# Rescheduling of the attention lead-in: Q/K transposes, modulation columns, filler matmuls and the first query-block transpose across TensorE, ScalarE, VectorE and GpSimd

A Trainium2 kernel in raw Bass, reviewed for correctness before it was run.

## The reference

~~~python
import numpy as np
import jax
import jax.numpy as jnp
def _softmax(x, axis=-1):
    return jax.nn.softmax(x, axis=axis)
def _gelu(x):
    return jax.nn.gelu(x, approximate=True)
def _silu(x):
    return jax.nn.silu(x)
def _sigmoid(x):
    return jax.nn.sigmoid(x)
def _layernorm(x, axis=-1, eps=1e-05):
    m = jnp.mean(x, axis=axis, keepdims=True)
    v = jnp.var(x, axis=axis, keepdims=True)
    return (x - m) / jnp.sqrt(v + eps)
def _scatter_add(tgt, idx, src, axis=0):
    return tgt.at[idx].add(src)
def _segment_sum(src, seg, n):
    return jax.ops.segment_sum(src, seg, n)
kernel_name = 'mk_adaln_d1_jaxref_r8_90346e'
def setup_inputs(seed: int=0):
    np.random.seed(seed)
    _w = jnp.asarray
    def _L0_attn_setup():
        import jax, jax.numpy as jnp
        import numpy as np
        HIDDEN = 256
        N_HEADS = 16
        N_KV_HEADS = 4
        HEAD_DIM = HIDDEN // N_HEADS
        ROPE_THETA = 10000.0
        B, S = (1, 256)
        def _apply_rope(x, position_ids, theta=ROPE_THETA):
            b, s, h, hd = x.shape
            dim_half = hd // 2
            inv_freq = 1.0 / theta ** (jnp.arange(0, dim_half, 2, dtype=jnp.float32) / dim_half)
            freqs = position_ids[:, :, None].astype(jnp.float32) * inv_freq[None, None, :]
            cos = jnp.cos(freqs)[:, :, None, :]
            sin = jnp.sin(freqs)[:, :, None, :]
            x_rot = x[..., :dim_half].reshape(b, s, h, dim_half // 2, 2)
            x0, x1 = (x_rot[..., 0], x_rot[..., 1])
            rotated = jnp.stack([x0 * cos - x1 * sin, x0 * sin + x1 * cos], axis=-1)
            rotated = rotated.reshape(b, s, h, dim_half)
            return jnp.concatenate([rotated, x[..., dim_half:]], axis=-1)
        key = jax.random.key(seed)
        k0, k1, k2, k3, k4 = jax.random.split(key, 5)
        std = 0.02
        return {'hidden_states': jax.random.normal(k0, (B, S, HIDDEN), dtype=jnp.float32), 'Wq': jax.random.normal(k1, (HIDDEN, N_HEADS * HEAD_DIM), dtype=jnp.float32) * std, 'Wk': jax.random.normal(k2, (HIDDEN, N_KV_HEADS * HEAD_DIM), dtype=jnp.float32) * std, 'Wv': jax.random.normal(k3, (HIDDEN, N_KV_HEADS * HEAD_DIM), dtype=jnp.float32) * std, 'Wo': jax.random.normal(k4, (HIDDEN, HIDDEN), dtype=jnp.float32) * std}
    _L0_attn_in = _L0_attn_setup()
    def _L0_ffn_setup():
        import jax, jax.numpy as jnp
        import numpy as np
        TOP_K = 4
        key = jax.random.key(seed)
        ks = jax.random.split(key, 8)
        B, S, H = (1, 128, 256)
        E, I = (60, 176)
        I_SH = 704
        s = 0.02
        return {'hidden_states': jax.random.normal(ks[0], (B, S, H), jnp.float32), 'gate_w': jax.random.normal(ks[1], (E, H), jnp.float32) * s, 'shared_gate_w': jax.random.normal(ks[2], (1, H), jnp.float32) * s, 'w13': jax.random.normal(ks[3], (E, 2 * I, H), jnp.float32) * s, 'w2': jax.random.normal(ks[4], (E, H, I), jnp.float32) * s, 'se_gate_up_w': jax.random.normal(ks[5], (2 * I_SH, H), jnp.float32) * s, 'se_down_w': jax.random.normal(ks[6], (H, I_SH), jnp.float32) * s}
    _L0_ffn_in = _L0_ffn_setup()
    _L0_c = _w((lambda *s: np.random.randn(*s).astype(np.float32) * 0.05)(1, 256))
    _L0_wmod = _w((lambda *s: np.random.randn(*s).astype(np.float32) * 0.05)(256, 6 * 256) * 256 ** (-0.5))
    _d = {'L0_attn_hidden_states': _L0_attn_in['hidden_states'], 'L0_attn_Wq': _L0_attn_in['Wq'], 'L0_attn_Wk': _L0_attn_in['Wk'], 'L0_attn_Wv': _L0_attn_in['Wv'], 'L0_attn_Wo': _L0_attn_in['Wo'], 'L0_ffn_gate_w': _L0_ffn_in['gate_w'], 'L0_ffn_shared_gate_w': _L0_ffn_in['shared_gate_w'], 'L0_ffn_w13': _L0_ffn_in['w13'], 'L0_ffn_w2': _L0_ffn_in['w2'], 'L0_ffn_se_gate_up_w': _L0_ffn_in['se_gate_up_w'], 'L0_ffn_se_down_w': _L0_ffn_in['se_down_w'], 'L0_c': _L0_c, 'L0_wmod': _L0_wmod}
    _x0 = _d['L0_attn_hidden_states']
    _d['L0_attn_hidden_states'] = jax.random.normal(jax.random.fold_in(jax.random.key(seed), 1), (1, 1024, 256), dtype=_x0.dtype)
    del _x0
    return _d
def reference(L0_attn_hidden_states, L0_attn_Wq, L0_attn_Wk, L0_attn_Wv, L0_attn_Wo, L0_ffn_gate_w, L0_ffn_shared_gate_w, L0_ffn_w13, L0_ffn_w2, L0_ffn_se_gate_up_w, L0_ffn_se_down_w, L0_c, L0_wmod):
    def _L0_attn_ref(hidden_states, Wq, Wk, Wv, Wo):
        import jax, jax.numpy as jnp
        import numpy as np
        HIDDEN = 256
        N_HEADS = 16
        N_KV_HEADS = 4
        HEAD_DIM = HIDDEN // N_HEADS
        ROPE_THETA = 10000.0
        B, S = (1, 256)
        def _apply_rope(x, position_ids, theta=ROPE_THETA):
            b, s, h, hd = x.shape
            dim_half = hd // 2
            inv_freq = 1.0 / theta ** (jnp.arange(0, dim_half, 2, dtype=jnp.float32) / dim_half)
            freqs = position_ids[:, :, None].astype(jnp.float32) * inv_freq[None, None, :]
            cos = jnp.cos(freqs)[:, :, None, :]
            sin = jnp.sin(freqs)[:, :, None, :]
            x_rot = x[..., :dim_half].reshape(b, s, h, dim_half // 2, 2)
            x0, x1 = (x_rot[..., 0], x_rot[..., 1])
            rotated = jnp.stack([x0 * cos - x1 * sin, x0 * sin + x1 * cos], axis=-1)
            rotated = rotated.reshape(b, s, h, dim_half)
            return jnp.concatenate([rotated, x[..., dim_half:]], axis=-1)
        b, s, _ = hidden_states.shape
        groups = N_HEADS // N_KV_HEADS
        q = (hidden_states @ Wq).reshape(b, s, N_HEADS, HEAD_DIM)
        k = (hidden_states @ Wk).reshape(b, s, N_KV_HEADS, HEAD_DIM)
        v = (hidden_states @ Wv).reshape(b, s, N_KV_HEADS, HEAD_DIM)
        position_ids = jnp.broadcast_to(jnp.arange(s)[None, :], (b, s))
        q = _apply_rope(q, position_ids)
        k = _apply_rope(k, position_ids)
        if groups > 1:
            k = jnp.repeat(k, groups, axis=2)
            v = jnp.repeat(v, groups, axis=2)
        scale = 1.0 / jnp.sqrt(jnp.float32(HEAD_DIM))
        scores = jnp.einsum('bshd,bthd->bhst', q, k) * scale
        attn = jax.nn.softmax(scores, axis=-1)
        out = jnp.einsum('bhst,bthd->bshd', attn, v)
        out = out.reshape(b, s, HIDDEN)
        return out @ Wo
    def _L0_ffn_ref(hidden_states, gate_w, shared_gate_w, w13, w2, se_gate_up_w, se_down_w):
        import jax, jax.numpy as jnp
        import numpy as np
        TOP_K = 4
        orig_shape = hidden_states.shape
        E, H = gate_w.shape
        I = w2.shape[2]
        x = hidden_states.reshape(-1, H)
        M = x.shape[0]
        gu = x @ se_gate_up_w.T
        I_sh = se_down_w.shape[1]
        shared = jax.nn.silu(gu[:, :I_sh]) * gu[:, I_sh:] @ se_down_w.T
        shared = shared * jax.nn.sigmoid(x @ shared_gate_w.T)
        logits = x @ gate_w.T
        probs = jax.nn.softmax(logits.astype(jnp.float32), axis=-1)
        weights, sel = jax.lax.top_k(probs, TOP_K)
        cw = jnp.zeros((M, E), jnp.float32).at[jnp.arange(M)[:, None], sel].add(weights)
        def step(acc, ews):
            w13_e, w2_e, cw_e = ews
            gu_e = x @ w13_e.T
            h = jax.nn.silu(gu_e[:, :I]) * gu_e[:, I:]
            return (acc + cw_e[:, None] * (h @ w2_e.T), None)
        sparse, _ = jax.lax.scan(step, jnp.zeros((M, H), jnp.float32), (w13, w2, cw.T))
        return (shared + sparse).reshape(orig_shape)
    x = L0_attn_hidden_states
    mod = (_silu(L0_c) @ L0_wmod).reshape(L0_c.shape[0], 6, 1, -1)
    sa, ca, ga, sb, cb, gb = (mod[:, 0], mod[:, 1], mod[:, 2], mod[:, 3], mod[:, 4], mod[:, 5])
    ga = (2 * (ga >= 0) - 1) * jnp.maximum(jnp.abs(ga), 0.25)
    gb = (2 * (gb >= 0) - 1) * jnp.maximum(jnp.abs(gb), 0.25)
    h = _layernorm(x, axis=-1) * (1 + ca) + sa
    x = x + ga * _L0_attn_ref(h, L0_attn_Wq, L0_attn_Wk, L0_attn_Wv, L0_attn_Wo)
    h = _layernorm(x, axis=-1) * (1 + cb) + sb
    x = x + gb * _L0_ffn_ref(h, L0_ffn_gate_w, L0_ffn_shared_gate_w, L0_ffn_w13, L0_ffn_w2, L0_ffn_se_gate_up_w, L0_ffn_se_down_w)
    return x
_drawn_inputs = setup_inputs
def setup_inputs(seed=0):
    import zlib
    import numpy as np
    out = dict(_drawn_inputs(seed))
    spreads = {}
    factors = {'L0_attn_Wq': 8.0,
     'L0_attn_Wk': 8.0,
     'L0_attn_Wv': 8.0,
     'L0_attn_Wo': 8.0,
     'L0_ffn_gate_w': 8.0,
     'L0_ffn_shared_gate_w': 8.0,
     'L0_ffn_w13': 8.0,
     'L0_ffn_w2': 8.0,
     'L0_ffn_se_gate_up_w': 8.0,
     'L0_ffn_se_down_w': 8.0,
     'L0_c': 8.0,
     'L0_wmod': 8.0}
    for name, (base, spread) in spreads.items():
        noise = np.random.default_rng([zlib.crc32(name.encode()), seed]).standard_normal(out[name].shape)
        drawn = base * np.exp(spread * noise) if base else spread * noise
        out[name] = jnp.asarray(drawn.astype(out[name].dtype))
    for name, factor in factors.items():
        out[name] = (out[name] * factor).astype(out[name].dtype)
    return out
~~~

## The kernel before

This version passed the check below.

Parts that the change does not touch are left out, as marked.

~~~python
import concourse.bass as bass
from concourse import mybir
from contextlib import ExitStack
FULL = 30
def blocks_of(full, experts):
    shared = (experts - full) // 2
    alone, halved = full // 2, shared // 2
    pairs = alone + halved
    blocks, one, two = [], 0, full
    for q in range(pairs):
        if ((q + 1) * halved + pairs // 4) // pairs > (q * halved + pairs // 4) // pairs:
            blocks += [[two, two + 1], [two + 2, two + 3]]
            two += 4
        else:
            blocks += [[one], [one + 1]]
            one += 2
    return blocks + [[r, r + 1] for r in range(two, experts, 2)] + [[r] for r in range(one, full)]
def adaln_layer(nc, x_in, cos_in, sin_in, c_in, wmod_in, wqkv_in, wo_in, wr_in, segu_in, sedn_in,
                w_in, plan_in, h2rows, ychoice, out):
    f32, bf16, i32, u32 = mybir.dt.float32, mybir.dt.bfloat16, mybir.dt.int32, mybir.dt.uint32
    ALU, ACT, AX = mybir.AluOpType, mybir.ActivationFunctionType, mybir.AxisListType
    S, D = x_in.shape
    P = 128
    NT, NC = S // P, D // P
    HD, NH, NG = 16, 16, 4
    HP = 32
    AR = 4 * HD
    BM = 2 * HD
    BR = BM + 2
    NP = NH // 2
    QKV = (NH + 2 * NG) * HD
    NE, TOPK = 60, 4
    I = (w_in.shape[2] - D - D // 2) // (2 * NC)
    I13 = 2 * I
    OWN = 112
    REST = I - OWN
    OWN_AT = (0, I + REST)
    HALF = P // 2
    W_OWN, W_REST = NC * I13, NC * I13 + D
    WL = W_REST + D // 2
    ISH = segu_in.shape[1] // 2
    SHH = ISH // 2
    NSC = (ISH + P - 1) // P
    SLAST = ISH - (NSC - 1) * P
    MAXOV = 33
    HOLDS = blocks_of(FULL, NE)
    SPARE = len(HOLDS)
    NBLK = SPARE + 1
    LOADS = [r for held in HOLDS for r in held]
    BLOCK_OF = [b for b, held in enumerate(HOLDS) for r in held]
    EPS = 1e-5
    RING = 10
    BUFS = RING
    XBUFS, FIRST = 2 * RING, RING
    U = 2 * NG
    LEAD = NT + 2
    STEPS = U * NT
    Q_FILL, O_FILL = [4 * NT + 3], []
    fills = 4 * LEAD + 1
    for n in range(STEPS):
        half = 2 * (n + LEAD < STEPS)
        fills += half
        if n % NT == 1 and n > NT:
            fills += 1
            O_FILL.append(fills)
        if n % NT == NT - 2 and n < STEPS - 2:
            fills += 1
            Q_FILL.append(fills)
        fills += half
    EARLY = NT - 3
    WARM = 16
    AT_BANK, WO_BANK, H2_BANK, LG_BANK, LAST_BANK = (5, 7, 5, 4), (5, 7, 5, 4), (4, 5, 5, 4), (7, 6), 4
    NB = SPARE + MAXOV
    LATE = SPARE % BUFS
    LATE_X = SPARE % XBUFS
    NBP = -(-NB // BUFS) * BUFS
    BY_ACT = (2, 3, 4, 5)
    LAST_OUT = (0, 1, 2, 3, 4, 5, 6, 7)
    ctx = ExitStack()
    with ctx:
        def sb(name, shape, dt=f32):
            return ctx.enter_context(nc.sbuf_tensor(name, shape, dt))
        def ps(name, shape):
            return ctx.enter_context(nc.psum_tensor(name, shape, f32))
        def sem(name):
            return ctx.enter_context(nc.semaphore(name))
        x = sb("x", [P, NT, D])
        xh = sb("xh", [P, NT, D])
        hT = sb("hT", [P, NC, S])
        qkv = sb("qkv", [P, NT, QKV])
        QS = sb("QS", [P, 3 * 4 * 512 * 2], bf16)
        QT = sb("QT", [P, NP, S], bf16)
        QSB = sb("QSB", [P, NT, NH, AR], bf16)
        QTB = sb("QTB", [P, 2, 2, 512], bf16)
        KT = sb("KT", [P, NG, S], bf16)
        negm = sb("negm", [P, 2, 4, 4])
        SC = sb("SC", [P, 2048])
        VA = sb("VA", [P, NT, NG, HP])
        QSA = QS[:, 0:NT * NH * BM].rearrange("p (t h c) -> p t h c", t=NT, h=NH)
        QSf = QS[:, :].bitcast(f32)
        PT = [QSf[:, 2048 * b:2048 * b + 2048].rearrange("p (j q) -> p j q", j=4) for b in range(3)]
        OT = sb("OT", [P, 512])
        MOD = sb("MOD", [P, 2, D])
# ... lines 104 to 144 left out
        KSA = SC[:, :].bitcast(bf16)[:, 0:NT * NG * 3 * HD].rearrange("p (t g c) -> p t g c", t=NT, g=NG)
        KSB = QS[:, NT * NH * AR:NT * NH * AR + NT * NG * AR].rearrange("p (t g c) -> p t g c", t=NT, g=NG)
# ... lines 147 to 156 left out
        AT = qkv[:, :, :].rearrange("p t n -> p (t n)")[:, 0:NT * D].rearrange("p (t n) -> p t n", t=NT)
        KTB = xh[:, :, :].rearrange("p t n -> p (t n)").bitcast(bf16).rearrange("p (g s) -> p g s", g=NG)
# ... lines 159 to 162 left out
        PR = QSBf[:, 0:2 * TOPK * NE].rearrange("p (b k e) -> p b k e", b=2, k=TOPK)
# ... lines 164 to 174 left out
        XG = carve(P, D, RING) + [qkvf[:, D * b:D * b + D] for b in range(XBUFS - RING)]
        XGT = carve(P, D, 2)
        YS = carve(P, D, 4) + [xhf[:, D * b:D * b + D] for b in range(BUFS - 4)]
        HS, HST = carve(P, 2 * I, 2), carve(P, 4 * P, 2)
        SL = [OT[:, I * b:I * b + I] for b in range(2)]
# ... lines 180 to 192 left out
        YG = [ringf[:, TOPK * D * t:TOPK * D * (t + 1)].rearrange("p (k n) -> p k n", k=TOPK) for t in range(NT)]
        EP = [ps(f"EP{p}", [P, 2, 512]) for p in range(2)]
        M2 = ps("M2", [P, 2, 512])
        PM = ps("PM", [P, 2, 512])
        BANK = [EP[0][:, 0], EP[0][:, 1], EP[1][:, 0], EP[1][:, 1], M2[:, 0], M2[:, 1], PM[:, 0], PM[:, 1]]
        PV = BANK[6]
        YP = [PM[:, :, P * i:P * i + P] for i in range(2)]
        MR = [BANK[4], BANK[5], BANK[7]]
        ld_x, ld_c, ld_rope, ld_mod = [sem("ld_x0"), sem("ld_x1")], sem("ld_c"), sem("ld_rope"), [sem("ld_mod0"), sem("ld_mod1")]
        ld_qkv, ld_wo, ld_wr, ld_sh = sem("ld_qkv"), sem("ld_wo"), sem("ld_wr"), sem("ld_sh")
        ld_w = [sem(f"ld_w{r}") for r in range(RING)]
        ld_plan, s_plan, s_count, s_look, s_route, m_rest = (sem(n) for n in ("ld_plan", "s_plan", "s_count", "s_look", "s_route", "m_rest"))
        s_eq, s_one, s_lo, s_hi, s_cells, s_read, s_tab = (sem(n) for n in ("s_eq", "s_one", "s_lo", "s_hi", "s_cells", "s_read", "s_tab"))
        h2_st, s_zero, m_next, s_over = sem("h2_st"), sem("s_zero"), sem("m_next"), sem("s_over")
        s_ident, s_const, s_iota, s_pad, s_rstd, s_va = (sem(n) for n in ("s_ident", "s_const", "s_iota", "s_pad", "s_rstd", "s_va"))
        s_ec, s_crep, s_mod, s_modev, s_modc, s_mod1 = (sem(n) for n in ("s_ec", "s_crep", "s_mod", "s_modev", "s_modc", "s_mod1"))
        s_var, s_h, s_tr, s_trev = (sem(n) for n in ("s_var", "s_h", "s_tr", "s_trev"))
        s_qkv, s_qkvev, s_rope, s_split, s_qs = (sem(n) for n in ("s_qkv", "s_qkvev", "s_rope", "s_split", "s_qs"))
        s_kb, s_qb, s_neg, s_negh, s_div, s_rsum, s_minus1 = (sem(n) for n in ("s_kb", "s_qb", "s_neg", "s_negh", "s_div", "s_rsum", "s_minus1"))
        s_qk, s_qkA, s_turn, s_k1, s_ropes = (sem(n) for n in ("s_qk", "s_qkA", "s_turn", "s_k1", "s_ropes"))
        s_k0 = sem("s_k0")
        m_fill, m_free, a_free, s_negm = sem("m_fill"), sem("m_free"), sem("a_free"), sem("s_negm")
        e_fill, e_done, pv_step = sem("e_fill"), sem("e_done"), sem("pv_step")
        s_at, s_atev, s_wog, s_ao, s_x1 = (sem(n) for n in ("s_at", "s_atev", "s_wog", "s_ao", "s_x1"))
        s_var2, s_h2, s_tr2, s_tr2ev = (sem(n) for n in ("s_var2", "s_h2", "s_tr2", "s_tr2ev"))
        s_lg, s_ld, s_pe, s_mask, s_weight = (sem(n) for n in ("s_lg", "s_ld", "s_pe", "s_mask", "s_weight"))
        s_gate, s_up, s_silu, s_shh, s_shtr, s_shT, s_dn, s_sh = (sem(n) for n in ("s_gate", "s_up", "s_silu", "s_shh", "s_shtr", "s_shT", "s_dn", "s_sh"))
        xg_ld, y_st = [sem(f"xg_ld{b}") for b in range(XBUFS)], [sem(f"y_st{b}") for b in range(BUFS)]
        m_xt, m_xtev, m_gu, m_silu, m_h, m_ht, m_htev, m_y, m_yev = (sem(f"m_{n}") for n in ("xt", "xtev", "gu", "silu", "h", "ht", "htev", "y", "yev"))
        o_ld = sem("o_ld")
        s_yg = [sem(f"s_yg{t}") for t in range(NT)]
        s_fin, out_st, dv, s_gated, s_weighted = sem("s_fin"), sem("out_st"), sem("dv"), sem("s_gated"), sem("s_weighted")
        block = ctx.enter_context(nc.Block())
        def q_unit(n):
            return n % NG, n // NG
        QK = [(0, "K", 0, 0), (0, "Q", 0, 0), (0, "Q", 0, 2), (0, "K", 0, 2), (0, "Q", 0, 4), (0, "Q", 0, 6),
              (1, "K", 0, 0), (1, "K", 0, 2), (0, "K", 1, 0), (0, "K", 1, 2), (1, "K", 1, 0), (1, "K", 1, 2),
              (1, "Q", 0, 0), (1, "Q", 0, 2), (1, "Q", 0, 4), (1, "Q", 0, 6)]
        QK_COUNT, MOD_AT = (6, 6, 8, 8, 10, 12, 12, 16, 16, 16), (1, 1, 3, 3, 5, 6, 8, 8)
        def max_part(k):
            u, i = divmod(k, NT)
            return u, i % 4, i // 4
        tt1 = slice(NT // 2, NT)
        q1 = qkv[:, tt1, 0:NH * HD].rearrange("p t (h d) -> p t h d", d=HD)
        HALVES = [slice(NT // 2 * h, NT // 2 * (h + 1)) for h in range(2)]
        def q_part(tt, i):
            return QSA[:, tt, :, HD * i:HD * i + HD]
        def k_part(buf, tt, i):
            return buf[:, tt, :, HD * i:HD * i + HD]
        def residual(tt, n):
            return qkv[:, tt, n * HD:(NH if n == 0 else NH + NG) * HD].rearrange("p t (h d) -> p t h d", d=HD)
        def rope_parts(tt, lo=0, hi=NH + NG):
            h, n = tt.start // 4, tt.stop - tt.start
            pr = qkv[:, tt, 0:(NH + NG) * HD].rearrange("p t (h i two) -> p t h i two", h=NH + NG, two=2)[:, :, lo:hi]
            cs = [w[:, tt, :].unsqueeze(2).to_broadcast([P, n, hi - lo, 4]) for w in (cosr, sinr)]
            R = [rt[h][:, k, tt.start - 4 * h:tt.stop - 4 * h].rearrange("p t (h i) -> p t h i", i=4)[:, :, lo:hi] for k in range(4)]
            return pr[:, :, :, 0:4, 0], pr[:, :, :, 0:4, 1], cs, R
        def qk_evac(item, bank):
            h, kind, part, j = item
            dst = QT if kind == "Q" else (KT, KTB)[part]
            return (dst[:, j:j + 2, 512 * h:512 * h + 512],
                    bank.bitcast(bf16).rearrange("p (j s) -> p j s", j=2))
        @block.sync
        def _(sp):
            wm = wmod_in.rearrange("(c p) n -> p c n", p=P)
            for h in range(2):
                sp.dma_start(x[:, 4 * h:4 * h + 4, :],
                             x_in[512 * h:512 * h + 512, :].rearrange("(t p) d -> p t d", p=P)).then_inc(ld_x[h], 16)
                if h == 0:
                    sp.dma_start(ccol[:, 0, :], c_in).then_inc(ld_c, 16)
                    sp.dma_start(wmod[:, :, 0:2 * D], wm[:, :, 0:2 * D]).then_inc(ld_mod[0], 16)
            sp.dma_start(wqkv[:, :, :], wqkv_in.rearrange("(c p) n -> p c n", p=P)).then_inc(ld_qkv, 16)
            sp.dma_start(cosr[:, :, :], cos_in).then_inc(ld_rope, 16)
            sp.dma_start(sinr[:, :, :], sin_in).then_inc(ld_rope, 16)
# ... lines 267 to 296 left out
            for b in range(BUFS):
                if b != LATE:
                    sp.wait_ge(y_st[b], 16 * len(range(b, NBLK, BUFS)))
            sp.wait_ge(y_st[LATE], nov * 16 + 16 * (SPARE // BUFS))
            for t in range(NT):
# ... lines 302 to 307 left out
        def _(pool):
# ... lines 309 to 322 left out
            for h in range(2):
                pool.wait_ge(s_const, 3)
                pool.wait_ge(s_var, h + 1)
                pool.tensor_tensor(rstd[:, 4 * h:4 * h + 4], veps[:, 4 * h:4 * h + 4], mhalf[:, 0:4], ALU.pow).then_inc(s_rstd, 1)
            def parts_of_k_in_B(h):
                tt = HALVES[h]
                pool.wait_ge(s_split, 4)
# ... lines 330 to 343 left out
            def divide(u):
                g, qh = q_unit(u)
                o = OT[:, :].rearrange("p (t j c) -> p t j c", t=4, j=4)
                pool.wait_ge(s_minus1, 1)
                pool.wait_ge(a_free, 2 * u + 3)
                if u < U - 2:
                    pool.tensor_tensor(rsum[:, u % 2], o[:, :, :, HD], minus1[:, 0:16].rearrange("p (t j) -> p t j", t=4), ALU.pow).then_inc(s_rsum, 1)
                pool.wait_ge(s_rsum, u + 1)
                pool.tensor_tensor(AT[:, 4 * qh:4 * qh + 4, 4 * HD * g:4 * HD * (g + 1)].rearrange("p t (j d) -> p t j d", j=4),
                                   o[:, :, :, 0:HD], rsum[:, u % 2].unsqueeze(3).to_broadcast([P, 4, 4, HD]), ALU.mult).then_inc(s_div, 1)
            pool.wait_ge(ld_rope, 32)
            pool.wait_ge(s_qkvev, NT)
            turned = [0]
            def then(ins):
                turned[0] += 1
                ins.then_inc(s_turn, 1)
                pool.wait_ge(s_turn, turned[0])
            def turn_half_1(lo, hi):
                a, b, cs, R = rope_parts(HALVES[1], lo, hi)
                pool.tensor_tensor(R[0], a, cs[0], ALU.mult)
                pool.tensor_tensor(R[1], b, cs[1], ALU.mult)
                pool.tensor_tensor(R[2], a, cs[1], ALU.mult)
                then(pool.tensor_tensor(R[3], b, cs[0], ALU.mult))
                pool.tensor_tensor(a, R[0], R[1], ALU.subtract)
                return pool.tensor_tensor(b, R[2], R[3], ALU.add)
            then(turn_half_1(NH, NH + NG))
            k1 = residual(HALVES[1], NH)
            pool.tensor_copy(k_part(KSA, HALVES[1], 0), k1).then_inc(s_k1, 1)
            pool.wait_ge(s_k1, 1)
            pool.tensor_tensor(k1, k1, k_part(KSA, HALVES[1], 0), ALU.subtract).then_inc(s_k1, 1)
            pool.wait_ge(s_k1, 2)
            pool.tensor_copy(k_part(KSA, HALVES[1], 2), k_part(KSA, HALVES[1], 0))
            pool.tensor_copy(k_part(KSA, HALVES[1], 1), k1).then_inc(s_k1, 1)
            turn_half_1(0, NH).then_inc(s_ropes, 1)
            parts_of_k_in_B(0)
            parts_of_k_in_B(1)
            pool.wait_ge(s_qs, 1)
            pool.tensor_tensor(q1, q1, q_part(HALVES[1], 0), ALU.subtract).then_inc(s_qs, 1)
            pool.wait_ge(s_split, 4)
            parts_of_q_in_B(0)
            pool.wait_ge(s_qs, 3)
            parts_of_q_in_B(1)
            minus_max(0)
            for h in range(2):
                tt = slice(4 * h, 4 * h + 4)
                pool.tensor_copy(VA[:, tt, :, 0:HD],
                                 qkv[:, tt, (NH + NG) * HD:].rearrange("p t (g d) -> p t g d", g=NG)).then_inc(s_va, 1)
            pool.memset(zero[:, :], 0).then_inc(s_zero, 1)
            pool.affine_select(out=upper[:, :], in_=onesb[:, :], compare_op=ALU.is_gt, fill=0.0,
                               base=0, pattern=[[1, P]], channel_multiplier=-1).then_inc(s_const, 1)
            numbers = small[:, 4 * P:5 * P + 1].bitcast(i32)
            pool.iota(numbers, pattern=[[1, P + 1]], base=0, channel_multiplier=0).then_inc(s_iota, 1)
            pool.wait_ge(s_iota, 1)
            pool.tensor_copy(iotaf[:, :], numbers).then_inc(s_iota, 1)
            pool.wait_ge(s_iota, 2)
            pool.iota(numbers[:, 0:1], pattern=[[0, 1]], base=1, channel_multiplier=1).then_inc(s_iota, 1)
            pool.wait_ge(s_iota, 3)
            pool.tensor_copy(one_up[:, :], numbers[:, 0:1]).then_inc(s_iota, 1)
            pool.wait_ge(s_iota, 4)
            pool.iota(numbers[:, 0:NBP].rearrange("p (a b) -> p a b", b=BUFS), pattern=[[0, NBP // BUFS], [P, BUFS]],
                      base=S * TOPK, channel_multiplier=1).then_inc(s_iota, 1)
            pool.wait_ge(s_iota, 5)
            pool.tensor_copy(apart[:, :], numbers[:, 0:NBP]).then_inc(s_iota, 1)
            pool.tensor_copy(iotab[:, :], iotaf[:, :]).then_inc(s_iota, 1)
            for u in range(U - 1):
                minus_max(u + 1)
                divide(u)
            for h in range(2):
                tt = slice(4 * h, 4 * h + 4)
                pool.wait_ge(s_var2, h + 1)
                pool.tensor_tensor(rstd[:, tt], veps[:, tt], mhalf[:, 0:4], ALU.pow).then_inc(s_rstd, 1)
                if h == 0:
                    pool.wait_ge(ld_sh, 48)
                    pool.wait_ge(s_wog, 2)
# ... lines 418 to 460 left out
        def _(act):
# ... lines 462 to 466 left out
                                               bank.rearrange("p (t c n) -> p t c n", t=2, c=NC)[:, :, c, :], ACT.Identity,
                                               scale=modc[:, k + 1, c:c + 1], bias=modc[:, k, c:c + 1])
                return ins
            act.wait_ge(s_modc, 1)
            def rows_T1(tp):
                act.wait_ge(s_tr, tp + 1)
                modulated(hT, BANK[3 + tp], tp, 0).then_inc(s_trev, 1)
            def qk(n):
                act.wait_ge(s_qk, n + 1)
                dst, src = qk_evac(QK[n], BANK[n % 4])
                nc.scalar.activation(dst, src, ACT.Copy).then_inc(s_qkA, 1)
            rows_T1(0)
            rows_T1(1)
            for t in range(NT):
                if t == 4:
                    rows_T1(2)
                    rows_T1(3)
                if t == 7:
                    qk(1)
                act.wait_ge(s_qkv, t + 1)
                nc.scalar.activation(qkv[:, t, :], BANK[(7 + t) % 8][:, 0:QKV], ACT.Copy).then_inc(s_qkvev, 1)
            def later_mod(b):
                act.wait_ge(s_mod, b + 2)
                if b == 0:
                    ins = nc.scalar.activation(MOD[:, :, :], BANK[6].rearrange("p (b n) -> p b n", b=2), ACT.Copy)
                else:
                    ins = nc.scalar.activation(modc[:, 3:5, :], BANK[6][:, 2 * NC:4 * NC].rearrange("p (k c) -> p k c", k=2), ACT.Copy)
                ins.then_inc(s_modev, 1)
            for n in range(2, 6):
                qk(n)
            qk(6)
            qk(7)
            act.wait_ge(s_ropes, 1)
            nc.scalar.activation(q_part(HALVES[1], 0), q1, ACT.Copy).then_inc(s_qs, 1)
            later_mod(0)
            for n in range(8, 12):
                qk(n)
            act.wait_ge(s_qs, 2)
            nc.scalar.activation(q_part(HALVES[1], 1), q1, ACT.Copy).then_inc(s_qs, 1)
            for n in range(12, len(QK)):
                qk(n)
            def take_B(u):
                act.wait_ge(m_fill, Q_FILL[u])
                src = MR[(Q_FILL[u] - 1) % 3].bitcast(bf16).rearrange("p (j s) -> p j s", j=2)
                nc.scalar.activation(QTB[0:AR + BR, u % 2], src[0:AR + BR], ACT.Copy).then_inc(a_free, 1)
            def take_output(u):
                act.wait_ge(m_fill, O_FILL[u])
                nc.scalar.activation(OT[:, :], MR[(O_FILL[u] - 1) % 3], ACT.Copy).then_inc(a_free, 1)
            def take_sums(u):
                act.wait_ge(pv_step, NT * (u + 1))
                if u:
                    act.wait_ge(s_div, u)
                nc.scalar.activation(OT[:, :], PV, ACT.Copy).then_inc(s_atev, 1)
            def attention_T(tp):
                act.wait_ge(s_at, tp + 1)
                for c in range(NC):
                    ins = nc.scalar.activation(hT[:, c, 256 * tp:256 * tp + 256].rearrange("p (t n) -> p t n", t=2),
                                               BANK[AT_BANK[tp]].rearrange("p (t c n) -> p t c n", t=2, c=NC)[:, :, c, :], ACT.Copy)
                ins.then_inc(s_trev, 1)
            def rows_T2(tp):
                act.wait_ge(s_tr2, tp + 1)
                modulated(h2T, BANK[H2_BANK[tp]], tp, 3).then_inc(s_tr2ev, 1)
            def router_exp(h):
                act.wait_ge(s_ld, h + 1)
                tt = slice(4 * h, 4 * h + 4)
                nc.scalar.activation(probs[:, tt, :], probs[:, tt, :], ACT.Exp).then_inc(s_pe, 1)
            take_B(0)
            later_mod(1)
            for n in range(STEPS):
                u, s = divmod(n, NT)
                if s == NT - 1 and n < STEPS - 1:
                    take_B(u + 1)
                if s == 2 and u:
                    take_output(u - 1)
                for p in range(2):
                    act.wait_ge(e_fill, 2 * n + p + 1)
                    if n >= 3 and p == 0:
                        act.wait_ge(pv_step, n - 2)
                    nc.scalar.activation(PT[n % 3][:, 2 * p:2 * p + 2, :], EP[p][:, :, :], ACT.Exp, scale=HD ** -0.5).then_inc(e_done, 1)
                if s == 0 and u:
                    take_sums(u - 1)
                if n in (STEPS - 10, STEPS - 9):
                    attention_T(n - STEPS + 10)
            act.wait_ge(s_mod1, 1)
            rows_T2(0)
            take_sums(U - 1)
            rows_T2(1)
            attention_T(2)
            attention_T(3)
            router_exp(0)
            def shared_evac(t):
                act.wait_ge(s_shtr, t + 1)
                if 0 < t < NT - 1:
                    act.wait_ge(s_dn, t)
                nc.scalar.activation(shT_of[t][:, 0:4, :], BANK[4].rearrange("p (c n) -> p c n", c=4), ACT.Copy)
                nc.scalar.activation(shT_of[t][:, 4:6, :], BANK[5][:, 0:2 * P].rearrange("p (c n) -> p c n", c=2), ACT.Copy).then_inc(s_shT, 1)
            def shared_silu(t):
                act.wait_ge(s_gate, t + 1)
                if t:
                    act.wait_ge(s_shh, t)
                nc.scalar.activation(shg.rearrange("p (a n) -> p a n", a=2), EP[0][:, :, 0:SHH], ACT.Silu).then_inc(s_silu, 1)
            shared_silu(0)
            rows_T2(2)
# ... lines 570 to 625 left out
        def _(dve):
# ... lines 627 to 684 left out
                for src, high, mid in which:
                    ins = nc.vector.tensor_copy(mid, src)
                ins.then_inc(s_split, 1)
            dve.wait_ge(s_qk, 1)
            dst, src = qk_evac(QK[0], BANK[0])
            nc.vector.tensor_copy(dst, src).then_inc(s_k0, 1)
            ring, taken = [0], [0]
            def take():
                ring[0] += 1
                taken[0] += 1
                dve.wait_ge(m_fill, ring[0])
                return MR[(ring[0] - 1) % 3]
            def row_max(k, heads):
                u, q, c = max_part(k)
                if k % NT == 0 and u >= 2:
                    dve.wait_ge(s_neg, u - 1)
                for j in heads:
                    src = take()
                    nc.vector.tensor_reduce(out=mx[:, u % 2, q, j, c:c + 1], in_=src, axis=AX.X, op=ALU.max).then_inc(m_free, 1)
                if k % NT == NT - 1 and heads[0] == 0:
                    minus_max(u)
            def minus_max(u):
                dve.wait_ge(m_free, 4 * NT * (u + 1))
                if u >= 2:
                    dve.wait_ge(s_negm, u - 1)
                nc.vector.tensor_reduce(out=negm[:, u % 2], in_=mx[:, u % 2], axis=AX.X, op=ALU.max, negate=True).then_inc(s_neg, 1)
            def take_output():
                g, qh = q_unit(U - 1)
                take()
                o = BANK[LAST_BANK].rearrange("p (t j c) -> p t j c", t=4, j=4)
                then(nc.vector.reciprocal(rsum[:, 0], o[:, :, :, HD]))
                nc.vector.tensor_tensor(AT[:, 4 * qh:4 * qh + 4, 4 * HD * g:4 * HD * (g + 1)].rearrange("p t (j d) -> p t j d", j=4),
                                        o[:, :, :, 0:HD], rsum[:, 0].unsqueeze(3).to_broadcast([P, 4, 4, HD]), ALU.mult).then_inc(m_free, 1)
            for k in range(LEAD):
                row_max(k, (2, 3))
                if k == NT:
                    ring[0] += 1
                row_max(k, (0, 1))
            for n in range(STEPS):
                k = n + LEAD
                if k < STEPS:
                    row_max(k, (2, 3))
                if n % NT == 1 and n > NT:
                    ring[0] += 1
                if n % NT == NT - 2 and n < STEPS - 2:
                    ring[0] += 1
                if k < STEPS:
                    row_max(k, (0, 1))
            dve.wait_ge(s_modev, 2)
            nc.vector.tensor_scalar(modc[:, 4, :], modc[:, 4, :], 1.0, None, ALU.add).then_inc(s_mod1, 1)
            for k in range(2):
                g0 = gtmp[:, 0, :]
                g1 = gtmp[:, 1, :]
                nc.vector.tensor_scalar(g0, MOD[:, k, :], 0.0, 2.0, ALU.is_ge, ALU.mult)
                then(nc.vector.scalar_tensor_tensor(out=g1, in0=MOD[:, k, :], scalar=-1.0, in1=MOD[:, k, :], op0=ALU.mult, op1=ALU.max))
                then(nc.vector.tensor_scalar(g1, g1, 0.25, None, ALU.max))
                ins = nc.vector.scalar_tensor_tensor(out=MOD[:, k, :], in0=g0, scalar=-1.0, in1=g1, op0=ALU.add, op1=ALU.mult)
                if k == 1:
                    ins.then_inc(s_wog, 1)
                    dve.wait_ge(s_wog, 2)
                else:
                    then(ins)
                    dve.wait_ge(ld_wo, 16)
                    nc.vector.tensor_tensor(wo[:, :, :], wo[:, :, :], MOD[:, 0:1, :].to_broadcast([P, NC, D]), ALU.mult).then_inc(s_wog, 1)
            dve.wait_ge(a_free, 2 * U - 1)
            nc.vector.reciprocal(rsum[:, U % 2], OT[:, :].rearrange("p (t j c) -> p t j c", t=4, j=4)[:, :, :, HD]).then_inc(s_rsum, 1)
            def second_norm(h):
                for tp in (2 * h, 2 * h + 1):
                    dve.wait_ge(s_ao, tp + 1)
                    nc.vector.tensor_tensor(x[:, 2 * tp:2 * tp + 2, :], x[:, 2 * tp:2 * tp + 2, :],
                                            BANK[WO_BANK[tp]].rearrange("p (t n) -> p t n", t=2), ALU.add).then_inc(s_x1, 1)
                    dve.wait_ge(s_x1, tp + 1)
                    for t in (2 * tp, 2 * tp + 1):
# ... lines 758 to 919 left out
            def hidden_T(p1, b, experts=2):
                dve.wait_ge(m_ht, p1)
                H = BANK[4 + b]
# ... lines 923 to 1000 left out
        def _(pe):
            mm, tr = nc.tensor.matmul, nc.tensor.transpose
            I_ = ident[:, :]
# ... lines 1004 to 1020 left out
            pe.wait_ge(ld_mod[0], 16)
            def keep_busy(n, bank=BANK[7]):
                for _ in range(n):
                    mm(bank[:, P:4 * P].rearrange("p (a n) -> p a n", a=3), onesb[:, :], onesb[:, :].unsqueeze(1).to_broadcast([P, 3, P]), start=True, stop=True)
            for m in range(2):
                for d in range(NC):
                    ins = mod_columns(0, BANK[0], ((m, d),))
                    if (m, d) != (1, NC - 1):
                        keep_busy(1)
            ins.then_inc(s_mod, 1)
            keep_busy(4)
            pe.wait_ge(s_ident, 2)
            def rows_T1(tp):
# ... lines 1034 to 1036 left out
            rows_T1(1)
            keep_busy(3)
            pe.wait_ge(ld_qkv, 16)
            pe.wait_ge(s_modc, 1)
            def later_mod(i):
                if i == 0:
                    pe.wait_ge(ld_mod[1], 16)
                    pe.wait_ge(s_qkvev, NT)
                if i == 4:
                    pe.wait_ge(s_modev, 1)
                if i < 4:
                    b, c = divmod(i, NC)
# ... lines 1049 to 1054 left out
            def transpose_qk(item, bank, done):
# ... lines 1056 to 1061 left out
                for i in range(2):
                    for t in range(4):
# ... lines 1064 to 1068 left out
                        else:
                            parts = [KSB[:, 4 * h + t, j + i, :]] * 2
                        n = P // len(parts)
                        for m, src in enumerate(parts):
                            ins = tr(b[n * m:n * m + n, o:o + P], src, identb[:, :])
                ins.then_inc(done, 1)
            def transpose_later(n):
                if n >= 5:
                    pe.wait_ge(s_qkA, n - 4)
                elif n == 4:
                    pe.wait_ge(s_k0, 1)
                transpose_qk(QK[n], BANK[n % 4], s_qk)
            for t in range(NT):
                if t == 4:
# ... lines 1083 to 1094 left out
            pe.wait_ge(s_k0, 1)
            pe.wait_ge(s_qkA, 1)
            pe.wait_ge(s_pad, 3)
            took = []
            def fill(taker):
                n = len(took)
                took.append(taker)
                if n >= 3:
# ... lines 1103 to 1111 left out
            def transpose_B(u):
                g, qh = q_unit(u)
                pe.wait_ge(s_qb, qh + 1)
                pe.wait_ge(s_negm, u + 1)
                b = fill(a_free).bitcast(bf16)
                for j in range(2):
                    for t in range(4):
# ... lines 1119 to 1122 left out
            def transpose_output(u):
                pe.wait_ge(s_atev, u + 1)
                b = fill(a_free if u < U - 1 else m_free)
                if u == U - 1:
                    b = BANK[LAST_BANK]
# ... lines 1128 to 1130 left out
                ins.then_inc(m_fill, 1)
            def scores(n, p):
                u, tt = divmod(n, NT)
                g, qh = q_unit(u)
# ... lines 1135 to 1140 left out
                for i in range(2):
                    rows = slice(AR * i, AR * i + BR)
                    ins = mm(EP[p][:, i, :], KTB[rows, g, keys], QTB[rows, u % 2, p, :], start=False, stop=True)
                ins.then_inc(e_fill, 1)
            def output(n):
                u, tt = divmod(n, NT)
                g, qh = q_unit(u)
                pe.wait_ge(e_done, 2 * n + 2)
                if tt == 0 and u:
                    pe.wait_ge(s_atev, u)
                for j in range(4):
                    ins = mm(PV[HP * j:HP * j + HP, :], VA[:, tt, g, :], PT[n % 3][:, j, :], start=tt == 0, stop=tt == NT - 1)
                ins.then_inc(pv_step, 1)
            def attention_T(tp):
                transpose_tiles(AT, BANK[AT_BANK[tp]], tp).then_inc(s_at, 1)
            def project(tp, tiles=(0, 1)):
                pe.wait_ge(s_wog, 1)
                pe.wait_ge(s_trev, NT // 2 + tp + 1)
                for t in tiles:
                    for c in range(NC):
                        ins = mm(BANK[WO_BANK[tp]][:, t * D:(t + 1) * D], hT[:, c, (2 * tp + t) * P:(2 * tp + t + 1) * P],
                                 wo[:, c, :], start=c == 0, stop=c == NC - 1)
                if t == 1:
                    ins.then_inc(s_ao, 1)
            def rows_T2(tp):
                pe.wait_ge(s_h2, tp // 2 + 1)
                transpose_tiles(AT, BANK[H2_BANK[tp]], tp).then_inc(s_tr2, 1)
            for k in range(LEAD):
                if k == NT // 2:
                    pe.wait_ge(s_qkA, QK.index((1, "K", 0, 0)))
                first, last = (QK_COUNT[k - 1] if k else 2), QK_COUNT[k]
                scores_for_max(k, (2, 3))
                mods = [i for i, at in enumerate(MOD_AT) if at == k]
                for i in mods[:1]:
                    later_mod(i)
                if k in (5, 6, 8):
                    keep_busy(3, BANK[6])
                if k == NT:
                    transpose_B(0)
                for n in range(first, (first + last + 1) // 2):
                    transpose_later(n)
                if k == LEAD - 1:
                    pe.wait_ge(s_qkA, len(QK) - 1)
                    pe.wait_ge(a_free, 1)
                    scores(0, 0)
                    scores(0, 1)
                scores_for_max(k, (0, 1))
                for n in range((first + last + 1) // 2, last):
                    transpose_later(n)
                for i in mods[1:]:
                    later_mod(i)
                if k in (5, 6):
                    keep_busy(3, BANK[6])
                if k == LEAD - 1:
                    pe.wait_ge(s_modev, 2)
                    keep_busy(6, BANK[6])
            pe.wait_ge(s_va, 4)
            pe.wait_ge(s_modev, 2)
            for n in range(STEPS):
                k = n + LEAD
                u = n // NT
                if n:
                    if n % NT == 0:
                        pe.wait_ge(a_free, 2 * u)
                    scores(n, 0)
                    scores(n, 1)
                if k < STEPS:
                    scores_for_max(k, (2, 3))
                if n:
                    output(n - 1)
                if n % NT == 1 and n > NT:
                    transpose_output(u - 1)
                if n % NT == NT - 2 and n < STEPS - 2:
                    transpose_B(u + 1)
                if k < STEPS:
                    scores_for_max(k, (0, 1))
                if n == STEPS - 10:
                    pe.wait_ge(m_free, took.count(m_free))
                    pe.wait_ge(s_div, U // 2)
                    attention_T(0)
                if n == STEPS - 9:
                    pe.wait_ge(a_free, took.count(a_free))
                    attention_T(1)
                if n in (STEPS - 8, STEPS - 7):
                    project(0, (n - STEPS + 8,))
                if n in (STEPS - 6, STEPS - 5):
                    project(1, (n - STEPS + 6,))
                if n == STEPS - 1:
                    pe.wait_ge(a_free, took.count(a_free))
                    rows_T2(0)
                    rows_T2(1)
# ... lines 1232 to 1356 left out
            def lanes_of(e):
                held = [k for k in range(NE) if BLOCK_OF[k] == e] if e < SPARE else [NE]
                n = P // len(held)
                return [(k % RING, k // RING + 1, n * i, n) for i, k in enumerate(held)]
            alone = [(0, 0, 0, P)]
# ... lines 1362 to 1371 left out
            def hidden_T(e, b, experts=2):
                pe.wait_ge(m_h, e)
                H = BANK[4 + b]
# ... lines 1375 to 1457 left out
def kernel(**inputs):
# ... lines 1459 to 1462 left out
    S, D = a["attn_hidden_states"].shape[1:]
    P, NC = 128, D // 128
    E, I2, _ = a["ffn_w13"].shape
    I = I2 // 2
# ... lines 1467 to 1490 left out
    for b, held in enumerate(blocks_of(FULL, E)):
        for i, r in enumerate(held):
            share = P // len(held)
            plan[r, 0:3] = P * b + share * i, P * b + share * i + share, share
    plan[:, 3], plan[:, 4] = np.arange(E)[::-1], np.arange(E)
# ... lines 1496 to 1499 left out
    args = [nc.dram_tensor("in_" + k, v.shape, f32, kind="ExternalInput").ap() for k, v in arrays.items()]
    tables = [nc.dram_tensor(k, shape, f32, kind="Internal").ap() for k, shape in
              (("h2rows", (S, D)), ("ychoice", (S * 4, D)))]
    o = nc.dram_tensor("out", (S, D), f32, kind="ExternalOutput").ap()
# ... lines 1504 to 1507 left out
~~~

## The change

The change smooths the ten lead-in trips before the main attention loop. It spreads the last Q/K transposes and the later modulation matmuls more evenly, and it moves `transpose_B(0)` behind the fourth score fill of trip 8. Short filler matmuls are placed in every middle trip so that TensorE stays busy and its clock stays up. GpSimd subtracts the Q residual earlier, and ScalarE takes the modulation columns and the first B block before the last Q/K evacuation, so that the first real scores can start right after the lead-in.

~~~diff
--- before.py
+++ after.py
@@ -54,9 +54,9 @@
     XBUFS, FIRST = 2 * RING, RING
     U = 2 * NG
     LEAD = NT + 2
     STEPS = U * NT
-    Q_FILL, O_FILL = [4 * NT + 3], []
+    Q_FILL, O_FILL = [4 * NT + 5], []
     fills = 4 * LEAD + 1
     for n in range(STEPS):
         half = 2 * (n + LEAD < STEPS)
         fills += half
@@ -227,9 +227,9 @@
             return n % NG, n // NG
         QK = [(0, "K", 0, 0), (0, "Q", 0, 0), (0, "Q", 0, 2), (0, "K", 0, 2), (0, "Q", 0, 4), (0, "Q", 0, 6),
               (1, "K", 0, 0), (1, "K", 0, 2), (0, "K", 1, 0), (0, "K", 1, 2), (1, "K", 1, 0), (1, "K", 1, 2),
               (1, "Q", 0, 0), (1, "Q", 0, 2), (1, "Q", 0, 4), (1, "Q", 0, 6)]
-        QK_COUNT, MOD_AT = (6, 6, 8, 8, 10, 12, 12, 16, 16, 16), (1, 1, 3, 3, 5, 6, 8, 8)
+        QK_COUNT, MOD_AT = (6, 6, 8, 8, 10, 12, 13, 15, 16, 16), (1, 1, 2, 3, 4, 4, 5, 6)
         def max_part(k):
             u, i = divmod(k, NT)
             return u, i % 4, i // 4
         tt1 = slice(NT // 2, NT)
@@ -375,11 +375,11 @@
             pool.tensor_copy(k_part(KSA, HALVES[1], 2), k_part(KSA, HALVES[1], 0))
             pool.tensor_copy(k_part(KSA, HALVES[1], 1), k1).then_inc(s_k1, 1)
             turn_half_1(0, NH).then_inc(s_ropes, 1)
             parts_of_k_in_B(0)
-            parts_of_k_in_B(1)
             pool.wait_ge(s_qs, 1)
             pool.tensor_tensor(q1, q1, q_part(HALVES[1], 0), ALU.subtract).then_inc(s_qs, 1)
+            parts_of_k_in_B(1)
             pool.wait_ge(s_split, 4)
             parts_of_q_in_B(0)
             pool.wait_ge(s_qs, 3)
             parts_of_q_in_B(1)
@@ -498,13 +498,13 @@
             qk(7)
             act.wait_ge(s_ropes, 1)
             nc.scalar.activation(q_part(HALVES[1], 0), q1, ACT.Copy).then_inc(s_qs, 1)
             later_mod(0)
-            for n in range(8, 12):
-                qk(n)
+            qk(8)
+            qk(9)
             act.wait_ge(s_qs, 2)
             nc.scalar.activation(q_part(HALVES[1], 1), q1, ACT.Copy).then_inc(s_qs, 1)
-            for n in range(12, len(QK)):
+            for n in range(10, len(QK) - 1):
                 qk(n)
             def take_B(u):
                 act.wait_ge(m_fill, Q_FILL[u])
                 src = MR[(Q_FILL[u] - 1) % 3].bitcast(bf16).rearrange("p (j s) -> p j s", j=2)
@@ -529,10 +529,11 @@
             def router_exp(h):
                 act.wait_ge(s_ld, h + 1)
                 tt = slice(4 * h, 4 * h + 4)
                 nc.scalar.activation(probs[:, tt, :], probs[:, tt, :], ACT.Exp).then_inc(s_pe, 1)
+            later_mod(1)
             take_B(0)
-            later_mod(1)
+            qk(len(QK) - 1)
             for n in range(STEPS):
                 u, s = divmod(n, NT)
                 if s == NT - 1 and n < STEPS - 1:
                     take_B(u + 1)
@@ -716,11 +717,11 @@
                 nc.vector.tensor_tensor(AT[:, 4 * qh:4 * qh + 4, 4 * HD * g:4 * HD * (g + 1)].rearrange("p t (j d) -> p t j d", j=4),
                                         o[:, :, :, 0:HD], rsum[:, 0].unsqueeze(3).to_broadcast([P, 4, 4, HD]), ALU.mult).then_inc(m_free, 1)
             for k in range(LEAD):
                 row_max(k, (2, 3))
+                row_max(k, (0, 1))
                 if k == NT:
                     ring[0] += 1
-                row_max(k, (0, 1))
             for n in range(STEPS):
                 k = n + LEAD
                 if k < STEPS:
                     row_max(k, (2, 3))
@@ -1172,29 +1173,26 @@
                 scores_for_max(k, (2, 3))
                 mods = [i for i, at in enumerate(MOD_AT) if at == k]
                 for i in mods[:1]:
                     later_mod(i)
-                if k in (5, 6, 8):
-                    keep_busy(3, BANK[6])
-                if k == NT:
-                    transpose_B(0)
                 for n in range(first, (first + last + 1) // 2):
                     transpose_later(n)
-                if k == LEAD - 1:
-                    pe.wait_ge(s_qkA, len(QK) - 1)
-                    pe.wait_ge(a_free, 1)
-                    scores(0, 0)
-                    scores(0, 1)
                 scores_for_max(k, (0, 1))
                 for n in range((first + last + 1) // 2, last):
                     transpose_later(n)
                 for i in mods[1:]:
                     later_mod(i)
-                if k in (5, 6):
-                    keep_busy(3, BANK[6])
-                if k == LEAD - 1:
-                    pe.wait_ge(s_modev, 2)
-                    keep_busy(6, BANK[6])
+                if k == 3:
+                    pe.wait_ge(s_qkA, 4)
+                    keep_busy(3, BANK[0])
+                if 4 <= k < LEAD - 1:
+                    keep_busy(2, BANK[6])
+                if k == NT:
+                    transpose_B(0)
+            pe.wait_ge(s_qkA, len(QK) - 1)
+            pe.wait_ge(a_free, 1)
+            scores(0, 0)
+            scores(0, 1)
             pe.wait_ge(s_va, 4)
             pe.wait_ge(s_modev, 2)
             for n in range(STEPS):
                 k = n + LEAD
~~~

## The check

The check is the build for the chip, then a run in the instruction-level simulator with its race detector on. The run must end, and the outputs must be finite and agree with the reference within bounds. The ways it can end:

A. it passes
B. a data race: two accesses to the same memory (SBUF, PSUM or DRAM) that nothing orders, a PSUM bank conflict among them
C. a semaphore race: a wait that different increments can meet, or an increment or clear that is not ordered with a wait and can change what the wait sees
D. deadlock or hang: instructions wait on each other for ever, whether the build finds the cycle, the simulator stops, or the run times out
E. NaN or inf turns up in an output or on the way
F. wrong values: finite, but they differ from the reference by more than the check allows
G. a read of memory that was never written or still holds another tile's data, or an access out of bounds
H. the build refuses the kernel: no space, an operand or instruction that the hardware rules do not allow, or a check of the builder such as low-precision accumulation
I. the chip stops the program with an error

## The review, before the run

**Fill ring (`MR`, three banks).**
- Trips 0 to 7 make 32 fills. Trip 8 now makes 4 before `transpose_B(0)`, so that transpose is fill 37, and `Q_FILL[0] = 4*NT + 5 = 37`.
- VectorE takes 36 and then skips one (`ring[0] += 1`). Trip 9 uses 38 to 41, which matches `fills = 4 * LEAD + 1`.
- `MR[(37-1)%3]` is the bank PE filled. The third fill of trip 9 reuses it behind `a_free`. Safe.

**Q/K transposes.**
- The counts now issue items 8–9 at k=4, 10–11 at k=5, 12 at k=6, 13–14 at k=7 and 15 at k=8. Each waits `s_qkA >= n-4` for its bank.
- ScalarE evacuates 1 to 15 in order, so `s_qkA` reaches 15. PE waits for that before `scores(0, 0)` writes EP. Safe.

**`keep_busy(3, BANK[0])` at k=3.** `pe.wait_ge(s_qkA, 4)` means that item 4, the last user of BANK[0], has been evacuated. Item 8 reuses the bank only at k=4. Safe.

**Hang.**
- `later_mod(4)` at k=4 needs `s_modev` 1. ScalarE gives it after `s_ropes` and `s_mod` 2, and `s_mod` 2 comes from `later_mod(3)` at k=3.
- GpSimd's `s_qs` chain 1, 2, 3 alternates with ScalarE and gets shorter.
- `take_B(0)` needs fill 37, which needs `s_negm` 1 and so `s_qs` 3. ScalarE has already issued that.
- `qk(15)` waits for a transpose that PE issues before `transpose_B(0)`. No cycle found.

**PT over QSA.** The first Exp writes PT[0], the same bytes as QSA. It follows `qk(15)` (PE reads done) and `take_B(0)` (GpSimd reads done, through `s_negm`). Safe.

**GpSimd reorder.** `parts_of_k_in_B(1)` writes KSB, which is disjoint from the QSA half that ScalarE writes meanwhile. Safe.

**BANK[6], first group.** `later_mod(2)` and `later_mod(3)` now sit in trips 2 and 3. No filler goes to BANK[6] between them, so the open accumulation keeps its written bits. ScalarE reads the result, and `later_mod(4)` waits for `s_modev` 1 before PE writes there again. Safe.

**BANK[6], second group: the least trusted place.**
- `MOD_AT = (1, 1, 2, 3, 4, 4, 5, 6)` puts `later_mod(7)` at k=6. ScalarE's `later_mod(1)` then reads `BANK[6][:, 2 * NC:4 * NC]`, columns 4 to 7, and raises `s_modev` to 2.
- PE now runs `if 4 <= k < LEAD - 1: keep_busy(2, BANK[6])`, so it also writes columns 128 to 511 of that bank at the ends of trips 6, 7 and 8.
- The old code issued no filler to BANK[6] after `later_mod(7)` until `pe.wait_ge(s_modev, 2)`. The surviving wait on `s_modev` 2 stands after the lead loop, too late for these fillers.

Other orderings that might cover it:
- ScalarE reads after `qk(14)`, which waits `s_qk >= 15`. That count comes from transpose 14, in the second half of trip 7. So the filler of trip 6 precedes the read, but the two of trip 7 come right after transpose 14 in PE order.
- Before the filler of trip 8, PE waits for VectorE's `m_free` and for `s_qkA >= 11`. Neither implies that `later_mod(1)` has run, since it comes after `qk(14)`.
- `transpose_B(0)` and its waits come after the filler.

The fillers of trips 7 and 8 and the ScalarE read are therefore unordered. The columns differ, so the values would survive. But the Trainium skill's PSUM page says TensorE and ScalarE accesses to one bank and quadrant collide even at disjoint columns. All 128 partitions are used on both sides. A race check that treats PSUM by bank reports this pair.

**Numerics.** Each modulation column is a closed group, as the old interleaved fillers already required. Clearing written bits between columns loses nothing.

The main doubt is whether the detector compares banks or bytes. The removed wait guarded exactly this disjoint-column pair, which suggests banks.

A 13%, B 80%, C 1%, D 3%, E 0.5%, F 1%, G 0.5%, H 0.5%, I 0.5%.

Forecast: B

## The result

The version failed with a data race.

~~~text
PsumBankConflict: PSUM bank conflict (core 0): Activation READ(PM) and the earlier PE WRITE(PM) both use PSUM bank 6, partitions 0-31, and nothing orders them: the earlier instruction is PE instruction #537 and engine Activation is only synchronized with PE instructions through #535. Two engines may not access one 2048-byte PSUM bank within the same 32-partition quadrant at the same time, reads included and whether or not their bytes overlap (here partitions 0-127 on PE and 0-127 on Activation): the bank is one single-ported RAM per partition and the hardware does not arbitrate. On trn2 the NEFF runs to completion and NRT reports TRAINIUM_NC_ERROR_TYPE_PSUM_COLLISION (NRT_EXEC_COMPLETED_WITH_ERR, code 1004), a colliding read can return corrupted data and a colliding Activation or DVE write is mostly dropped; measured for every pairing of a PE write, an Activation read or write and a DVE read or write in one block, clean across quadrants and across banks. Order the two with a semaphore wait, or put them on different banks. (neuron-cc's scheduler fences such pairs, in a pass concourse does not run; Tile serializes the accesses to each PSUM bank.)
Prior Instruction I-4477 :  PE Matmult out=[dt.float32@PM_set+128:[[1024, 128], [1, 384]]] in=[dt.bfloat16@onesb_set:[[128, 128], [0, 3], [1, 128]], dt.bfloat16@onesb_set:[[128, 128], [1, 128]]] start_tensor_calc=True stop_tensor_calc=True tile_size=(128, 128) tile_position=(0, 0) 
Current Instruction I-1675 : ACT Activation wait:S[s_mod]>=3 out=[dt.float32@modc_set+6:[[12, 128], [1, 4]]] in=[dt.float32@PM_set+4:[[1024, 128], [1, 4]], 0, 1, 0] func=ActivationFunctionType.Copy  update:S[s_modev]++1
~~~

## The repair

A later version passed the same check. Against the failing version:

~~~diff
--- before.py
+++ after.py
@@ -1178,21 +1178,26 @@
                     transpose_later(n)
                 scores_for_max(k, (0, 1))
                 for n in range((first + last + 1) // 2, last):
                     transpose_later(n)
                 for i in mods[1:]:
                     later_mod(i)
                 if k == 3:
                     pe.wait_ge(s_qkA, 4)
                     keep_busy(3, BANK[0])
-                if 4 <= k < LEAD - 1:
+                if k in (4, 5):
+                    keep_busy(3, BANK[6])
+                if k == NT - 1:
+                    pe.wait_ge(s_qkA, 12)
+                    keep_busy(2, BANK[0])
+                if k == NT:
+                    pe.wait_ge(s_modev, 2)
                     keep_busy(2, BANK[6])
-                if k == NT:
                     transpose_B(0)
             pe.wait_ge(s_qkA, len(QK) - 1)
             pe.wait_ge(a_free, 1)
             scores(0, 0)
             scores(0, 1)
             pe.wait_ge(s_va, 4)
             pe.wait_ge(s_modev, 2)
             for n in range(STEPS):
                 k = n + LEAD
~~~

## Why

**The fault.** PSUM bank 6 (`BANK[6]`, the first half of `PM`) holds the later modulation columns. ScalarE's `later_mod(1)` reads `BANK[6][:, 2 * NC:4 * NC]`, columns 4 to 7. TensorE's `keep_busy(n, BANK[6])` writes `bank[:, P:4 * P]`, columns 128 to 511, on all 128 partitions. The tool prints exactly these two accesses: the matmul into `PM_set+128` over 384 columns, and the Activation that reads `PM_set+4` over 4 columns after `wait:S[s_mod]>=3`.

With the new `MOD_AT = (1, 1, 2, 3, 4, 4, 5, 6)`, the last modulation matmul, `later_mod(7)`, is issued at `k == 6`. Once transpose 14 of trip 7 is done too, ScalarE may read the bank. The new line `if 4 <= k < LEAD - 1:` with `keep_busy(2, BANK[6])` goes on writing it at the ends of trips 6, 7 and 8. The surviving TensorE wait on that read, `pe.wait_ge(s_modev, 2)`, stands after the lead loop, as does the wait on `s_qkA` 15 that would also cover it; the first wait on `a_free` 1, which would cover it too, comes only with the third fill of trip 9, after these fillers.

In the version before, `later_mod(7)` was the last item of trip 8. The next filler into `BANK[6]` came in trip 9, behind its own `pe.wait_ge(s_modev, 2)`. The change moved the producer two trips earlier, removed that wait and put fillers in the gap.

**The numbers in the message.** Before `later_mod(1)`, ScalarE's last other wait on TensorE is in `qk(14)`: `act.wait_ge(s_qk, n + 1)`, that is 15. In trip 7 `first` is 13 and `last` is 15, so transpose 13 goes in the first half and transpose 14 in the second. No modulation item is due at 7, so two fillers follow directly. If each `mm` call is one TensorE instruction, transpose 14 ends at #535 and the fillers are #536 and #537. That fits "only synchronized with PE instructions through #535". The numbering is an inference from the count.

**The repair.**
- `if k in (4, 5):` limits the unguarded `BANK[6]` fillers to trips that precede `later_mod(7)`. The read cannot start there, because it needs `s_mod` 3.
- At `k == NT - 1` the filler moves to `BANK[0]` behind `pe.wait_ge(s_qkA, 12)`. Item 12 is the last Q/K item in that bank, and `qk(12)` is the twelfth increment. This removes the reported pair.
- At `k == NT`, `pe.wait_ge(s_modev, 2)` now stands before `keep_busy(2, BANK[6])`. This orders the trip 8 fillers, which no printed wait ordered before.

This is a cure: every TensorE write of the bank after `later_mod(7)` now follows the read, and the trip 7 fillers go to another bank. The new wait before `transpose_B(0)` makes no cycle, because ScalarE already runs `later_mod(1)` ahead of `take_B(0)`. With the earlier ScalarE order it would have closed one (not run).

The count of 3 in place of 2 in trips 4 and 5 has nothing to do with the fault. Dropping the trip 6 filler was not needed for it either, since that filler precedes transpose 14 and so lies within what ScalarE had waited for.

**Not settled.** The run stopped at the first pair, so a report for the trip 8 fillers alone is not run. The lines of TensorE's `later_mod` that raise `s_mod` are left out; the code and the tool show the wait for 3.

## On a chip

It could do harm on a chip: the Trainium skill's PSUM page reports that a TensorE write and a ScalarE read of one bank and quadrant collide even at disjoint columns. The run then ends with status 1004, and the read can return wrong data, here the scale and bias of the second normalisation. Whether the two actually overlap depends on timing, and no chip run is shown.

## The review in hindsight

The review was right, and the deciding step was to follow the order in both engines after `later_mod(7)` had moved to `k=6`. It set the new fillers of trips 6 to 8 against ScalarE's read and saw that the remaining `s_modev` 2 wait stands after the loop.

It then tested the orderings that might have covered the pair. The filler of trip 6 is covered by `qk(14)`, while "the two of trip 7 come right after transpose 14 in PE order". The message agrees with this: the synchronised point is two TensorE instructions before the conflicting one.

It also did not let the disjoint columns settle the matter. It left open whether the detector compares banks or bytes, and read the removed wait in the old code as evidence for banks. The tool confirms the bank rule.

No real flaw shows in the part that decided the forecast.

## What to carry to other kernels

When a producer into a PSUM bank is moved earlier, list every later write to that bank up to the consumer's release, dummy matmuls included. Each must be ordered before or after the read, or go to another bank or quadrant. Columns that do not overlap give no protection, because two engines may not use one bank and quadrant unordered, reads included. When a wait is deleted or moved past a loop, name the accesses it used to separate and find what orders them now.
